# A change to a kernel

A Trainium2 kernel in raw Bass. Each change is traced through the code before it is run; then its result is given, and at the end why.

## The inputs

From the reference program:

~~~python
kernel_name = 'mk_adaln_ffn_d1_seqx_r4_3c47a5'
_drawn_inputs = setup_inputs
def setup_inputs(seed: int=0):
    np.random.seed(seed)
    _w = jnp.asarray
    def _rec_inputs():
        import jax
        import jax.numpy as jnp
        _rk = jax.random.key(seed)
        x = -7.109e-05 + 0.9999 * jax.random.normal(jax.random.fold_in(_rk, 1), (64, 64, 1024), jnp.float32)
        _lenS = 64 - jax.random.randint(jax.random.fold_in(_rk, 7), (64,), 0, max(1, 64 // 4) + 1, jnp.int32)
        _lenS2 = 64 - jax.random.randint(jax.random.fold_in(_rk, 8), (64,), 0, max(1, 64 // 4) + 1, jnp.int32)
        itok_B_0_15 = jax.random.randint(jax.random.fold_in(_rk, 11), (64,), 0, 16, jnp.int32)
        return (x, itok_B_0_15)
    x, itok_B_0_15 = _rec_inputs()
    def _L0_cond_setup():
        import jax, jax.numpy as jnp
        import numpy as np
        NUM_CONDITIONS = 16
        IN_CH = 64
        OUT_CH = 64
        B = 64
        T = 1024
        key = jax.random.key(seed)
        k_x, k_w, k_c = jax.random.split(key, 3)
        x = jax.random.normal(k_x, (B, IN_CH, T), dtype=jnp.float32)
        bound = float(np.sqrt(6.0 / IN_CH))
        weights = jax.random.uniform(k_w, (NUM_CONDITIONS, IN_CH, OUT_CH), dtype=jnp.float32, minval=-bound, maxval=bound)
        condition = jax.random.randint(k_c, (B,), 0, NUM_CONDITIONS, dtype=jnp.int64)
        return {'x': x, 'weights': weights, 'condition': condition}
    _L0_cond_all = _L0_cond_setup()
    _L0_cond_in = {k: v for k, v in _L0_cond_all.items() if k in ('weights',)}
    del _L0_cond_all
    def _L0_ffn_setup():
        import jax, jax.numpy as jnp
        import numpy as np
        import math
        B, S, IN, OUT = (4, 512, 1024, 1024)
        E, R, K = (8, 64, 128)
        SCALE = 64.0 / 64.0
        MULTIPLIER = 1.0
        key = jax.random.key(seed)
        ks = jax.random.split(key, 6)
        return {'x': jax.random.normal(ks[0], (B, S, IN), jnp.float32), 'W_org': jax.random.normal(ks[1], (OUT, IN), jnp.float32) * 0.02, 'lora_down': jax.random.normal(ks[2], (E, IN, R), jnp.float32) * 0.02, 'lora_up': jax.random.normal(ks[3], (E, R, OUT), jnp.float32) * 0.02, 'lora_keys': jax.random.normal(ks[4], (E, K), jnp.float32), 'Wq': jax.random.normal(ks[5], (K, IN), jnp.float32) * 0.02}
    _L0_ffn_all = _L0_ffn_setup()
    _L0_ffn_in = {k: v for k, v in _L0_ffn_all.items() if k in ('W_org', 'lora_down', 'lora_up', 'lora_keys', 'Wq')}
    del _L0_ffn_all
    return {'x': x, 'itok_B_0_15': itok_B_0_15, 'L0_cond_weights': _L0_cond_in['weights'], 'L0_ffn_W_org': _L0_ffn_in['W_org'], 'L0_ffn_lora_down': _L0_ffn_in['lora_down'], 'L0_ffn_lora_up': _L0_ffn_in['lora_up'], 'L0_ffn_lora_keys': _L0_ffn_in['lora_keys'], 'L0_ffn_Wq': _L0_ffn_in['Wq']}
def setup_inputs(seed=0):
    import zlib
    import numpy as np
    out = dict(_drawn_inputs(seed))
    spreads = {}
    factors = {'L0_ffn_lora_keys': 8.0, 'L0_ffn_Wq': 8.0}
    for name, (base, spread) in spreads.items():
        noise = np.random.default_rng([zlib.crc32(name.encode()), seed]).standard_normal(out[name].shape)
        drawn = base * np.exp(spread * noise) if base else spread * noise
        out[name] = jnp.asarray(drawn.astype(out[name].dtype))
    for name, factor in factors.items():
        out[name] = (out[name] * factor).astype(out[name].dtype)
    return out
~~~

## The kernel

This version passes the check below. Parts that the changes do not touch are left out, as marked.

~~~python
from contextlib import ExitStack
import concourse.bass as bass
from concourse import mybir
P = 128
F32 = mybir.dt.float32
F32R = mybir.dt.float32r
I32 = mybir.dt.int32
ALU = mybir.AluOpType
ACT = mybir.ActivationFunctionType
AX = mybir.AxisListType
PASSES = ((0, 0), (1, 0), (0, 1))
P1, P2, P6, P7, P5, P3, P4 = range(7)
# ... lines 13 to 24 left out
):
    B, C, IN = x.shape
    NCOND = cond_w.shape[0]
    OUT = w_org.shape[0]
    E, _, R = lora_down.shape
    K = wq.shape[0]
    ER = E * R
    BT = P // C
    T = B // BT
    NQ = T // 4
    NP = T // 2
    KC = IN // P
    EC = ER // P
    OC = OUT // P
    N = 512
    BQ = 4 * BT
    DP = 4
# ... lines 42 to 47 left out
    down_v = lora_down.rearrange("(n a) (k p) r -> n p (a k) r", n=DP, k=KC)
# ... lines 49 to 53 left out
    with ExitStack() as ctx:
# ... lines 55 to 58 left out
        def sem(name):
            return ctx.enter_context(nc.semaphore(name))
        tu = [at(f"tu_{s}", 28672 * n, [P, NS, 2, N], F32R) for n, s in enumerate("hl")]
        down = [at(f"down_{s}", 57344 + 16384 * n, [P, KC, ER], F32R) for n, s in enumerate("hl")]
        yq = [at(f"yq_{s}", 90112 + 16384 * n, [P, KC, N], F32R) for n, s in enumerate("hl")]
        y_full = at("y_full", 122880, [P, 8, 4, P])
# ... lines 65 to 69 left out
        wq_raw = at("wq_raw", 172032, [P, IN])
# ... lines 71 to 94 left out
        ident = small("ident", [P, P])
        ones_r = small("ones_r", [P, P], F32R)
        gate = small("gate", [P, E, KC])
        keys_sb = small("keys_sb", [E, K])
        keys_t = small("keys_t", [K, E])
# ... lines 100 to 113 left out
        h_ps = psum("h_ps", [P, 2, N])
        x_ps = psum("x_ps", [P, 2, N])
        w_ps = psum("w_ps", [P, 2, N])
        keys_ps = h_ps[:, 0, 0:E]
        gate_ps = h_ps[:, 1, 128:128 + KC * E].rearrange("p (k e) -> p k e", e=E)
        scores = h_ps[:, 1, 0:2 * BQ * E]
        cond_loaded = sem("cond_loaded")
        keys_loaded = sem("keys_loaded")
        x_loaded = [sem(f"x_loaded_{i}") for i in range(4)]
        cw_loaded = [sem(f"cw_loaded_{i}") for i in range(4)]
        down_loaded = [sem(f"down_loaded_{n}") for n in range(DP)]
        wq_loaded = sem("wq_loaded")
        up_loaded = [sem(f"up_loaded_{n}") for n in range(EC)]
# ... lines 127 to 135 left out
        keys_turned = sem("keys_turned")
        keys_ready = sem("keys_ready")
        gate_done = sem("gate_done")
        gate_ready = sem("gate_ready")
        down_hi = sem("down_hi")
        down_lo = [sem(f"down_lo_{n}") for n in range(DP)]
# ... lines 142 to 144 left out
        tu_lo_pool = sem("tu_lo_pool")
        y_done = sem("y_done")
# ... lines 147 to 155 stand in the diff
        z_lo = sem("z_lo")
        scores_done = sem("scores_done")
        scores_ready = sem("scores_ready")
# ... lines 159 to 164 left out
        h_done = sem("h_done")
        g_ready = sem("g_ready")
# ... lines 167 to 172 left out
        r4_ready = sem("r4_ready")
        c11_ready = sem("c11_ready")
        c12_ready = sem("c12_ready")
# ... lines 176 to 200 left out
        def raw_piece(n):
            return down_raw[n][:, :].rearrange("p (a k r) -> p a k r", a=EP, k=KC)
# ... lines 203 to 232 left out
        def _(sp):
            def load_x(t):
                i = t % 4
                if t >= 4:
                    sp.wait_ge(y_done, 2 * (t - 3))
                sp.dma_start(x_sb[:, i, :], x_v[t, :, :]).then_inc(x_loaded[i], 16)
            def load_cw(t):
                i = t % 4
                if t >= 4:
                    sp.wait_ge(cw_ready, t - 3)
# ... lines 243 to 248 stand in the diff
                t, r = n // 2, n % 2
                sp.wait_ge(*copied(n))
                sp.dma_start(y_dram[t // 2, :, 4 * r:4 * r + 4, t % 2, :],
                             y_full[:, n % 8, :, :]).then_inc(y_stored[n % 8], 16)
            def store_r(j, b, ready):
                sp.wait_ge(ready, j + 1)
                sp.dma_start(r_dram[j, :, b, :], blk[j % 2][:, b, :]).then_inc(r_stored[j % 2], 16)
            def load_org(c):
                if c < 4:
                    sp.wait_ge(y_done, 2 * (T - 3 + c))
                else:
                    sp.wait_ge(org_turned, 2 * (c - 3))
                sp.dma_start(x_sb[:, c % 4, :], org_v[c]).then_inc(org_loaded[c % 4], 16)
            def load_yb(p):
                for n in range(4 * p, 4 * p + 4):
                    sp.wait_ge(y_stored[n % 8], 16 * (n // 8 + 1))
# ... lines 265 to 271 left out
            def load_xb(p, h):
                sp.dma_start(blkx[:, h, :, :].rearrange("p n s -> p (n s)"), x_rows[p, h]).then_inc(xb_loaded[h], 16)
            def store_out(p, b, added):
                sp.wait_ge(x_added, 4 * p + added)
                h, n = b // 2, b % 2
                sp.dma_start(out_rows[p, h][:, n * N:(n + 1) * N], blk[p % 3][:, b, :]).then_inc(out_stored[p % 3], 16)
            load_x(0)
            load_x(1)
            sp.wait_ge(cond_loaded, 16)
            sp.wait_ge(first_steps, 1)
            load_cw(0)
# ... lines 283 to 303 stand in the diff
                load_cw(t)
                load_x(t)
            for q in range(NQ):
                j0, j1 = 2 * q, 2 * q + 1
# ... lines 308 to 323 left out
                if q == NQ - 1:
                    for s in (P1, P2, P4):
                        sp.wait_ge(ga_hi[s], NP - 1)
                        sp.wait_ge(ga_lo[s], NP - 1)
                    for s in range(4):
                        sp.wait_ge(s_ready[s], NP - 1)
# ... lines 330 to 346 left out
            for p in range(NP):
                store_out(p, 0, 1)
                store_out(p, 3, 2)
                if p + 2 < NP:
                    if p == 0:
                        sp.wait_ge(tb_hi, 7)
                        sp.wait_ge(tb_lo, 7)
                    else:
                        sp.wait_ge(out_stored[(p - 1) % 3], 64 * ((p - 1) // 3 + 1))
                    load_r(p + 2)
                    for n in (P1, P2, P4):
                        sp.wait_ge(ba_hi[n], p + 1)
                        sp.wait_ge(ba_lo[n], p + 1)
                    for n in range(4):
                        sp.wait_ge(bs_ready[n], p + 1)
# ... lines 362 to 367 left out
                    load_xb(p + 1, 1)
            for i in range(3):
# ... lines 370 to 381 stand in the diff
                if t >= 3:
                    pool.wait_ge(y_done, 2 * (t - 2))
                pool.tensor_copy(cws[:, t % 3, :, :, :],
                                 cw_sb[:, i, :, :].rearrange("p b (d h) -> p b h d", h=2)).then_inc(cw_ready, 1)
            def split_up(n, hi):
                pool.wait_ge(tu_hi, hi)
                pool.tensor_tensor(tu[1][:, n, :, :], TU[n], tu[0][:, n, :, :], ALU.subtract).then_inc(tu_lo_pool, 1)
            def split_down(n):
                pool.wait_ge(down_loaded[n], 16)
                pool.wait_ge(down_hi, n + 1)
                pool.tensor_tensor(down_piece(1, n), raw_piece(n), down_piece(0, n),
                                   ALU.subtract).then_inc(down_lo[n], 1)
# ... lines 394 to 400 left out
            pool.memset(ident[:, :], 0.0).then_inc(first_steps, 1)
            pool.memset(ones_r[:, :].bitcast(F32), 1.0).then_inc(first_steps, 1)
            pool.wait_ge(first_steps, 2)
            pool.affine_select(out=ident[:, :], in_=ident[:, :], compare_op=ALU.not_equal, fill=1.0,
                               base=0, pattern=[[-1, P]], channel_multiplier=1).then_inc(first_steps, 1)
# ... lines 406 to 432 stand in the diff
                add_x(p, 1, o12_ready)
# ... lines 434 to 441 stand in the diff
                for b in range(BT):
                    which = act.value_load(cond_sb[0:1, BT * t + b:BT * t + b + 1], min_val=0, max_val=NCOND - 1)
                    act.dma_start(cw_sb[b * C:(b + 1) * C, t % 4, b, :], cond_w[which, :, :]).then_inc(cw_loaded[t % 4], 16)
            def copy_y(n):
# ... lines 446 to 453 stand in the diff
                t, r = n // 2, n % 2
# ... lines 455 to 462 stand in the diff
            def split_z(q):
                act.wait_ge(z_ready, q + 1)
                copy(zs[:, 0, :], z[:, :], z_hi)
            def exps(q):
                act.wait_ge(sdiff_ready, q + 1)
                nc.scalar.activation(sexp[:, :, :], sdiff[:, :, :], ACT.Exp,
                                     scale=1.0 / (C * float(K) ** 0.5)).then_inc(sexp_ready, 1)
            def hi_block(j, n, h, c):
                act.wait_ge(g_ready, EC * (j // 2) + 2 * c + 2)
                if j == 0 and n == P1:
                    act.wait_ge(down_lo[2], 1)
                    act.wait_ge(down_lo[3], 1)
# ... lines 475 to 477 left out
            def hi_sum(j, n, s):
                act.wait_ge(s_ready[s], j + 1)
                if j >= 1:
                    act.wait_ge(up_done[n], j)
                copy(g_slot(0, n), g_sum(s), ga_hi[n])
            def take_r(j, b, after, ready):
                act.wait_ge(up_done[after], j + 1)
                if j < 2:
                    act.wait_ge(tu_hi, 6 + j)
                    act.wait_ge(tu_lo, 4 + j)
                else:
                    act.wait_ge(r_stored[j % 2], 64 * (j // 2))
                copy(blk[j % 2][:, b, :], x_ps[:, j % 2, :], ready)
            def split_up(n, value):
                act.wait_ge(tu_sum, value)
                copy(tu[0][:, n, :, :], TU[n], tu_hi)
            def split_org(n):
                copy(tb[0][n][:, :, :], TBF[n], tb_hi)
# ... lines 496 to 503 stand in the diff
                if c < 4:
                    copy(org_f[0][0][:, :, c * P:(c + 1) * P], y_ps[:, 0, :].rearrange("p (k n) -> p k n", k=4), org_a)
                else:
                    act.wait_ge(org_turned, 2 * c + 2)
                    copy(org_f[1][1][:, :, (c - 4) * P:(c - 3) * P],
# ... lines 509 to 514 left out
            def b_hi_sum(p, n, s):
# ... lines 516 to 518 left out
                copy(b_slot(0, n), b_sum(s), ba_hi[n])
            act.dma_start(cond_sb[:, :], cond_v).then_inc(cond_loaded, 16)
            act.dma_start(keys_sb[:, :], lora_keys).then_inc(keys_loaded, 16)
            act.wait_ge(cond_loaded, 16)
# ... lines 523 to 554 stand in the diff
                else:
                    take_org(0)
                if q == 0:
                    for m in range(EC):
# ... lines 559 to 564 stand in the diff
                else:
                    take_org(1)
                hi_block(j0, P1, 0, 0)
                hi_sum(j0, P7, 2)
                if q == 0:
                    split_up(P3, 0)
                if more:
                    copy_y(n + 4)
                    copy_y(n + 5)
                else:
                    take_org(2)
# ... lines 576 to 584 stand in the diff
                hi_block(j0, P2, 0, 1)
                if more:
                    copy_y(n + 7)
# ... lines 588 to 638 stand in the diff
                take_r(j1, 3, P5, r4_ready)
                if more:
                    split_y(n + 7)
                else:
                    act.wait_ge(up_done[P7], NP)
                    b_hi_block(0, P1, 0, 0)
                take_r(j1, 1, P3, c12_ready)
            act.wait_ge(up_done[P4], NP)
# ... lines 647 to 670 left out
        def _(dve):
            def sub(dst, a, b, done):
                nc.vector.tensor_tensor(dst, a, b, ALU.subtract).then_inc(done, 1)
            def add(dst, a, b, done):
                nc.vector.tensor_tensor(dst, a, b, ALU.add).then_inc(done, 1)
            def copy_y(n):
                dve.wait_ge(y_done, n + 1)
                nc.vector.tensor_copy(y_full[:, n % 8, :, :],
                                      y_bank(n).rearrange("p (k n) -> p k n", k=4)).then_inc(y_copied_dve, 1)
# ... lines 680 to 693 stand in the diff
                sub(down_piece(1, n), raw_piece(n), down_piece(0, n), down_lo[n])
            def gate_sums(q):
                dve.wait_ge(y_summed, 8 * q + 8)
                nc.vector.tensor_tensor(yg[:, :, :, :],
                                        ysum[:, :, :].rearrange("p k b -> p b k").unsqueeze(2).to_broadcast([P, BQ, E, KC]),
                                        gate[:, :, :].unsqueeze(1).to_broadcast([P, BQ, E, KC]),
                                        ALU.mult).then_inc(yg_ready, 1)
                dve.wait_ge(yg_ready, q + 1)
                if q >= 1:
                    dve.wait_ge(z_hi, q)
                nc.vector.tensor_reduce(z[:, :].rearrange("p (b e) -> p b e", b=BQ), yg[:, :, :, :], AX.X,
                                        ALU.add).then_inc(z_ready, 1)
            def split_z(q):
                dve.wait_ge(z_ready, q + 1)
                dve.wait_ge(z_hi, q + 1)
                sub(zs[:, 1, :], z[:, :], zs[:, 0, :], z_lo)
            def softmax_first(q):
                dve.wait_ge(scores_done, q + 1)
                nc.vector.tensor_reduce(ssb[:, :, :].rearrange("p b e -> p (b e)"),
                                        scores.rearrange("p (h n) -> p n h", h=2), AX.X,
                                        ALU.add).then_inc(scores_ready, 1)
                dve.wait_ge(scores_ready, q + 1)
                nc.vector.tensor_reduce(smax[:, :], ssb[:, :, :], AX.X, ALU.max).then_inc(smax_ready, 1)
                dve.wait_ge(smax_ready, q + 1)
                nc.vector.tensor_tensor(sdiff[:, :, :], ssb[:, :, :],
                                        smax[:, :].unsqueeze(2).to_broadcast([P, BQ, E]),
                                        ALU.subtract).then_inc(sdiff_ready, 1)
            def softmax_last(q):
# ... lines 722 to 732 left out
            def scale_h(q, m):
                dve.wait_ge(coef_ready, 2 * q + 2)
                dve.wait_ge(h_done, EC * q + m + 1)
                if q == 0 and m == 0:
                    dve.wait_ge(down_lo[0], 1)
                    dve.wait_ge(down_lo[1], 1)
                if q >= 1:
# ... lines 740 to 746 stand in the diff
            def sum_1(j):
                dve.wait_ge(g_ready, EC * (j // 2) + 4)
                if j >= 1:
                    dve.wait_ge(ga_hi[P5], j)
                    dve.wait_ge(ga_lo[P5], j)
# ... lines 752 to 759 left out
            def sum_3(j):
                dve.wait_ge(g_ready, EC * (j // 2) + 2)
                if j >= 1:
                    dve.wait_ge(ga_hi[P7], j)
                    dve.wait_ge(ga_lo[P7], j)
                sub(g_sum(2), g_block(j, 0, 0), g_block(j, 1, 0), s_ready[2])
            def sum_4(j):
                dve.wait_ge(s_ready[1], j + 1)
                if j >= 1:
                    dve.wait_ge(ga_hi[P3], j)
                    dve.wait_ge(ga_lo[P3], j)
                sub(g_sum(3), g_block(j, 0, 1), g_sum(1), s_ready[3])
            def lo_block(j, n, h, c):
                dve.wait_ge(ga_hi[n], j + 1)
                dve.wait_ge(g_ready, EC * (j // 2) + 2 * c + 2)
                sub(g_slot(1, n), g_block(j, h, c), g_slot(0, n), ga_lo[n])
            def lo_sum(j, n, s):
                dve.wait_ge(ga_hi[n], j + 1)
                dve.wait_ge(s_ready[s], j + 1)
                sub(g_slot(1, n), g_sum(s), g_slot(0, n), ga_lo[n])
            def end_c11(j):
                dve.wait_ge(up_done[P2], j + 1)
                dve.wait_ge(r1_ready, j + 1)
                add(blk[j % 2][:, 0, :], w_ps[:, 0, :], blk[j % 2][:, 0, :], c11_ready)
            def end_c22(j):
                dve.wait_ge(up_done[P7], j + 1)
                dve.wait_ge(r4_ready, j + 1)
                add(blk[j % 2][:, 3, :], w_ps[:, 1, :], blk[j % 2][:, 3, :], c22_ready)
            def end_c21(j):
                dve.wait_ge(up_done[P4], j + 1)
                dve.wait_ge(r2_ready, j + 1)
                add(blk[j % 2][:, 2, :], w_ps[:, 1, :], blk[j % 2][:, 2, :], c21_ready)
            def split_up(n, value):
                dve.wait_ge(tu_hi, value)
                sub(tu[1][:, n, :, :], TU[n], tu[0][:, n, :, :], tu_lo)
            def split_org(n, value):
                dve.wait_ge(tb_hi, value)
                sub(tb[1][n][:, :, :], TBF[n], tb[0][n][:, :, :], tb_lo)
# ... lines 798 to 804 stand in the diff
                                      y_ps[:, 1, :].rearrange("p (k n) -> p k n", k=4)).then_inc(org_b, 1)
            def sum_org(c):
                cols = slice((c - 4) * P, (c - 3) * P)
                dve.wait_ge(org_turned, 2 * c + 1)
                dve.wait_ge(tb_lo, 1)
                b12 = y_ps[:, 0, :].rearrange("p (k n) -> p k n", k=4)
                sub(org_f[0][0][:, :, cols], b12, org_f[0][0][:, :, cols], t1_part)
                dve.wait_ge(org_c, c - 3)
                sub(org_f[0][1][:, :, cols], org_f[1][1][:, :, cols], b12, t3_part)
            def b_sum_1(p):
                dve.wait_ge(yb_loaded[p % 2], 32 * (p // 2 + 1))
                if p >= 1:
                    dve.wait_ge(ba_hi[P5], p)
                    dve.wait_ge(ba_lo[P5], p)
# ... lines 819 to 833 left out
            def b_sum_4(p):
                dve.wait_ge(bs_ready[1], p + 1)
                if p >= 1:
                    dve.wait_ge(ba_hi[P3], p)
                    dve.wait_ge(ba_lo[P3], p)
# ... lines 839 to 855 left out
            def end_o22(p):
                dve.wait_ge(base_done[P7], p + 1)
                dve.wait_ge(b4_ready, p + 1)
                add(blk[p % 3][:, 3, :], w_ps[:, 1, :], blk[p % 3][:, 3, :], o22_ready)
            def end_o21(p):
# ... lines 861 to 916 stand in the diff
                else:
                    take_org(2)
                if q == 0:
# ... lines 920 to 925 stand in the diff
                sum_1(j0)
                sum_2(j0)
                lo_block(j0, P2, 0, 1)
# ... lines 929 to 938 stand in the diff
                    sub(U21, U21, U22, tu_sum)
# ... lines 940 to 984 stand in the diff
            end_c21(NP - 1)
            b_lo_block(0, P2, 0, 1)
            split_org(P3, 3)
# ... lines 988 to 1028 left out
        def _(pe):
            def make_y(n):
# ... lines 1031 to 1038 left out
                elif n >= 8:
                    pe.wait_ge(*copied(n - 2))
                for k in range(4):
                    col = (4 * r + k) * P
                    mm = nc.tensor.matmul(y_bank(n)[:, k * P:(k + 1) * P], x_sb[:, i, col:col + P],
# ... lines 1044 to 1074 stand in the diff
                pe.wait_ge(ga_hi[n], j + 1)
                pe.wait_ge(ga_lo[n], j + 1)
                if j == 0:
                    pe.wait_ge(tu_hi, built)
                    if n in (P2, P3):
# ... lines 1080 to 1082 left out
                for e in range(2):
                    for i, (s, w) in enumerate(PASSES):
                        mm = nc.tensor.matmul(bank, ga[s][:, n, e, :], tu[w][:, n, e, :],
                                              start=(first and e == 0 and i == 0), stop=(e == 1 and i == 2),
                                              skip_group_check=True)
                mm.then_inc(up_done[n], 1)
            def up_1(j):
                if j >= 2:
                    pe.wait_ge(c12_ready, j - 1)
# ... lines 1092 to 1112 left out
            def turn_org(c):
# ... lines 1114 to 1123 left out
                for a in range(2):
                    for k in range(4):
                        col = (4 * a + k) * P
                        mm = nc.tensor.transpose(y_ps[:, a, k * P:(k + 1) * P], x_sb[:, c % 4, col:col + P], ident[:, :])
                    mm.then_inc(org_turned, 1)
            def base_product(p, n, bank, first, built):
# ... lines 1130 to 1134 left out
                for k in range(4):
                    for i, (s, w) in enumerate(PASSES):
                        mm = nc.tensor.matmul(bank, ba[s][n][:, k, :], tb[w][n][:, k, :],
                                              start=(first and k == 0 and i == 0), stop=(k == 3 and i == 2),
                                              skip_group_check=True)
                mm.then_inc(base_done[n], 1)
            def base_1(p):
# ... lines 1142 to 1145 left out
                else:
                    pe.wait_ge(c12_ready, NP)
# ... lines 1148 to 1163 left out
            def base_5(p):
                pe.wait_ge(b2_ready, p + 1)
                base_product(p, P5, x_ps[:, p % 2, :], False, 6)
            def base_3(p):
                pe.wait_ge(b4_ready, p + 1)
                base_product(p, P3, x_ps[:, p % 2, :], False, 3)
            def base_4(p):
# ... lines 1171 to 1200 stand in the diff
                    turn_org(4)
                up_6(j0)
                up_7(j0)
                if not more:
                    turn_org(5)
                up_5(j0)
                up_1(j1)
                if not more:
                    turn_org(6)
                up_3(j0)
                up_4(j0)
# ... lines 1212 to 1219 stand in the diff
                up_3(j1)
                up_4(j1)
# ... lines 1222 to 1249 left out
~~~

## The check

Each version is built for the chip and then run in the instruction-level simulator with its race detector on. The run must end, and the outputs must be finite and agree with the reference within bounds. A version can fail by a data race, a semaphore race, a deadlock, NaN or inf, wrong values, a read of memory that it has not written, or a refusal by the build. The simulator fills memory that was never written with NaN and refuses most reads of bytes that still belong to an earlier tile.

## Change 1, to the kernel above

~~~diff
--- before.py
+++ after.py
@@ -147,9 +147,9 @@
         y_copied = sem("y_copied")
         y_copied_dve = sem("y_copied_dve")
         y_summed = sem("y_summed")
-        y_hi = sem("y_hi")
-        y_lo_dve = sem("y_lo_dve")
-        y_lo_pool = sem("y_lo_pool")
+        y_hi = [sem(f"y_hi_{r}") for r in range(2)]
+        y_lo = [sem(f"y_lo_{r}") for r in range(2)]
+        h_part = sem("h_part")
         yg_ready = sem("yg_ready")
         z_ready = sem("z_ready")
         z_hi = sem("z_hi")
@@ -243,6 +243,8 @@
                 for b in range(BT):
                     which = sp.value_load(cond_sb[0:1, BT * t + b:BT * t + b + 1], min_val=0, max_val=NCOND - 1)
                     sp.dma_start(cw_sb[b * C:(b + 1) * C, i, b, :], cond_w[which, :, :]).then_inc(cw_loaded[i], 16)
+            def load_down(n):
+                sp.dma_start(raw_piece(n).rearrange("p a k r -> p (a k) r"), down_v[n]).then_inc(down_loaded[n], 16)
             def load_up(n):
                 sp.dma_start(up_raw[:, n, :, :].rearrange("p h s -> p (h s)"), up_v[n]).then_inc(up_loaded[n], 16)
             def store_y(n):
@@ -283,21 +285,25 @@
             load_x(2)
             load_cw(2)
             load_x(3)
+            load_down(0)
+            load_down(1)
             sp.dma_start(wq_raw[:, :], wq).then_inc(wq_loaded, 16)
             load_cw(4)
             load_x(4)
+            load_down(2)
+            load_down(3)
             store_y(0)
             store_y(1)
+            load_cw(5)
+            load_x(5)
             load_up(0)
+            load_up(1)
             store_y(2)
             store_y(3)
-            load_up(1)
-            load_cw(5)
-            load_x(5)
+            load_up(2)
+            load_up(3)
             store_y(4)
             store_y(5)
-            load_up(2)
-            load_up(3)
             store_y(6)
             store_y(7)
             for t in (6, 7):
@@ -370,12 +376,10 @@
                 sp.wait_ge(out_stored[i], 64 * ((NP - 1 - i) // 3 + 1))
         @block.gpsimd
         def _(pool):
-            def split_y(n):
-                t = n // 2
-                i = t % 4
-                pool.wait_ge(y_hi, n + 1)
-                pool.tensor_tensor(yq[1][:, 4:8, i * P:(i + 1) * P], y_full[:, n % 8, :, :],
-                                   yq[0][:, 4:8, i * P:(i + 1) * P], ALU.subtract).then_inc(y_lo_pool, 1)
+            def split_y(t):
+                pool.wait_ge(y_hi[1], t + 1)
+                pool.tensor_tensor(yq[1][:, 4:8, t * P:(t + 1) * P], y_full[:, 2 * t + 1, :, :],
+                                   yq[0][:, 4:8, t * P:(t + 1) * P], ALU.subtract).then_inc(y_lo[1], 1)
             def turn_cw(t):
                 i = t % 4
                 pool.wait_ge(cw_loaded[i], 16 * BT * (t // 4 + 1))
@@ -406,27 +410,23 @@
             turn_cw(0)
             turn_cw(1)
             turn_cw(2)
-            split_y(1)
             turn_cw(3)
-            split_y(3)
             turn_cw(4)
-            split_y(5)
-            split_y(7)
+            split_down(1)
+            for t in range(4):
+                split_y(t)
             turn_cw(5)
-            split_down(1)
-            turn_cw(6)
             split_down(2)
             split_down(3)
             for q in range(NQ - 1):
                 if q == 0:
+                    turn_cw(6)
                     split_up(P2, 2)
                     turn_cw(7)
                     split_up(P3, 3)
                 else:
                     for m in range(4):
                         turn_cw(4 * (q + 1) + m)
-                for i in range(4):
-                    split_y(8 * (q + 1) + 2 * i + 1)
             for p in range(NP):
                 add_x(p, 0, o11_ready)
                 add_x(p, 3, o22_ready)
@@ -434,8 +434,6 @@
                 add_x(p, 2, o21_ready)
         @block.scalar
         def _(act):
-            def load_down(n):
-                act.dma_start(raw_piece(n).rearrange("p a k r -> p (a k) r"), down_v[n]).then_inc(down_loaded[n], 16)
             def copy(dst, src, done):
                 nc.scalar.activation(dst, src, ACT.Copy).then_inc(done, 1)
             def load_cw(t):
@@ -446,8 +444,8 @@
                 t, r = n // 2, n % 2
                 act.wait_ge(y_done, n + 1)
                 if n >= 8:
-                    act.wait_ge(y_summed, n - 7)
-                    act.wait_ge((y_lo_dve, y_lo_pool)[r], t - 3)
+                    act.wait_ge(y_summed, max(n - 7, 8))
+                    act.wait_ge(y_lo[r], t - 3)
                     act.wait_ge(y_stored[n % 8], 16 * (n // 8))
                 copy(y_full[:, n % 8, :, :], y_bank(n).rearrange("p (k n) -> p k n", k=4), y_copied)
             def split_y(n):
@@ -455,8 +453,8 @@
                 i = t % 4
                 act.wait_ge(*copied(n))
                 if n >= 8:
-                    act.wait_ge(h_done, EC * (n // 8))
-                copy(yq[0][:, 4 * r:4 * r + 4, i * P:(i + 1) * P], y_full[:, n % 8, :, :], y_hi)
+                    act.wait_ge(*((h_part, n // 8) if r == 0 else (h_done, EC * (n // 8))))
+                copy(yq[0][:, 4 * r:4 * r + 4, i * P:(i + 1) * P], y_full[:, n % 8, :, :], y_hi[r])
             def split_down(n):
                 act.wait_ge(down_loaded[n], 16)
                 copy(down_piece(0, n), raw_piece(n), down_hi)
@@ -496,8 +494,8 @@
             def take_org(c):
                 act.wait_ge(org_turned, 2 * c + 1)
                 if c == 0:
-                    act.wait_ge(y_lo_dve, T)
-                    act.wait_ge(y_lo_pool, T)
+                    act.wait_ge(y_lo[0], T)
+                    act.wait_ge(y_lo[1], T)
                     act.wait_ge(y_summed, 2 * T)
                     for n in range(8):
                         act.wait_ge(y_stored[n], 16 * NQ)
@@ -523,32 +521,25 @@
             act.wait_ge(first_steps, 1)
             load_cw(1)
             load_cw(3)
-            load_down(0)
-            load_down(1)
             copy_y(0)
             split_y(0)
-            split_y(1)
             copy_y(2)
             split_y(2)
-            split_y(3)
-            split_down(0)
             copy_y(4)
             split_y(4)
-            split_y(5)
-            load_down(2)
+            split_down(0)
             copy_y(6)
             split_y(6)
-            split_y(7)
-            load_down(3)
             split_down(1)
-            split_z(0)
+            for t in range(4):
+                split_y(2 * t + 1)
             split_down(2)
-            exps(0)
             split_down(3)
             for q in range(NQ):
                 j0, j1 = 2 * q, 2 * q + 1
                 n = 8 * (q + 1)
                 more = q < NQ - 1
+                split_z(q)
                 if more:
                     copy_y(n)
                     copy_y(n + 1)
@@ -559,6 +550,7 @@
                         act.wait_ge(up_loaded[m], 16)
                     split_up(P1, 0)
                     split_up(P2, 0)
+                exps(q)
                 if more:
                     copy_y(n + 2)
                     copy_y(n + 3)
@@ -576,9 +568,11 @@
                 if q == 0:
                     split_up(P6, 3)
                     split_up(P7, 3)
-                if q == 0:
                     split_up(P5, 3)
                 if more:
+                    split_y(n)
+                    split_y(n + 2)
+                    split_y(n + 4)
                     copy_y(n + 6)
                 else:
                     take_org(3)
@@ -588,51 +582,43 @@
                 hi_sum(j0, P6, 1)
                 hi_sum(j0, P5, 0)
                 take_r(j0, 0, P1, r1_ready)
-                hi_sum(j0, P3, 3)
-                if more:
-                    split_y(n)
-                    if q == 0:
-                        split_up(P4, 4)
+                if more:
+                    split_y(n + 6)
                 else:
                     act.wait_ge(org_a, 4)
                     split_org(P1)
                 hi_block(j1, P1, 0, 0)
+                hi_sum(j0, P3, 3)
+                if q == 0:
+                    split_up(P4, 4)
                 take_r(j0, 2, P6, r2_ready)
                 hi_block(j0, P4, 1, 1)
-                if more:
-                    split_y(n + 1)
-                else:
+                if not more:
                     take_org(4)
+                take_r(j0, 3, P5, r4_ready)
                 hi_sum(j1, P6, 1)
-                take_r(j0, 3, P5, r4_ready)
-                if more:
-                    split_y(n + 2)
-                    split_z(q + 1)
-                else:
+                if not more:
                     take_org(5)
                 hi_block(j1, P2, 0, 1)
                 take_r(j1, 0, P1, r1_ready)
                 hi_sum(j1, P5, 0)
+                take_r(j0, 1, P3, c12_ready)
+                if more:
+                    split_y(n + 1)
+                hi_sum(j1, P7, 2)
                 if more:
                     split_y(n + 3)
-                take_r(j0, 1, P3, c12_ready)
-                hi_sum(j1, P7, 2)
-                if more:
-                    split_y(n + 4)
                 else:
                     take_org(6)
                     act.wait_ge(org_b, 4)
                     split_org(P2)
                 hi_sum(j1, P3, 3)
                 take_r(j1, 2, P6, r2_ready)
-                if more:
-                    split_y(n + 5)
-                else:
+                if not more:
                     take_org(7)
                 hi_block(j1, P4, 1, 1)
                 if more:
-                    split_y(n + 6)
-                    exps(q + 1)
+                    split_y(n + 5)
                 else:
                     act.wait_ge(org_c, 4)
                     split_org(P3)
@@ -680,14 +666,17 @@
             def sum_y(n):
                 t, r = n // 2, n % 2
                 dve.wait_ge(*copied(n))
+                if n >= 8:
+                    dve.wait_ge(yg_ready, n // 8)
                 nc.vector.tensor_reduce(ysum[:, 4 * r:4 * r + 4, BT * (t % 4):BT * (t % 4) + BT],
                                         y_full[:, n % 8, :, :].rearrange("p k (b d) -> p k b d", b=BT),
                                         AX.X, ALU.add).then_inc(y_summed, 1)
             def split_y(n):
-                i = (n // 2) % 4
-                dve.wait_ge(y_hi, n + 1)
-                sub(yq[1][:, 0:4, i * P:(i + 1) * P], y_full[:, n % 8, :, :],
-                    yq[0][:, 0:4, i * P:(i + 1) * P], y_lo_dve)
+                t, r = n // 2, n % 2
+                i = t % 4
+                dve.wait_ge(y_hi[r], t + 1)
+                sub(yq[1][:, 4 * r:4 * r + 4, i * P:(i + 1) * P], y_full[:, n % 8, :, :],
+                    yq[0][:, 4 * r:4 * r + 4, i * P:(i + 1) * P], y_lo[r])
             def split_down(n):
                 dve.wait_ge(down_loaded[n], 16)
                 dve.wait_ge(down_hi, n + 1)
@@ -740,7 +729,7 @@
                     for n in ((P1,), (P2, P4))[m // 2]:
                         dve.wait_ge(ga_hi[n], 2 * q)
                 nc.vector.tensor_tensor(g32[:, :, m, :].rearrange("p w (b d) -> p w b d", d=C),
-                                        h_ps[:, m % 2, :].rearrange("p (w b d) -> p w b d", w=2, d=C),
+                                        (x_ps, h_ps)[m // 2][:, m % 2, :].rearrange("p (w b d) -> p w b d", w=2, d=C),
                                         coef[:, m, :].rearrange("p (w b) -> p w b", w=2).unsqueeze(3).to_broadcast(
                                             [P, 2, BQ // 2, C]),
                                         ALU.mult).then_inc(g_ready, 1)
@@ -798,7 +787,7 @@
             def take_org(c):
                 dve.wait_ge(org_turned, 2 * c + 2)
                 if c == 0:
-                    dve.wait_ge(y_lo_pool, T)
+                    dve.wait_ge(y_lo[1], T)
                     for n in range(8):
                         dve.wait_ge(y_stored[n], 16 * NQ)
                 nc.vector.tensor_copy(org_f[1][0][:, :, c * P:(c + 1) * P],
@@ -861,56 +850,57 @@
                 dve.wait_ge(base_done[P4], p + 1)
                 dve.wait_ge(b2_ready, p + 1)
                 add(blk[p % 3][:, 2, :], w_ps[:, 1, :], blk[p % 3][:, 2, :], o21_ready)
+            dve.wait_ge(keys_turned, 1)
+            nc.vector.tensor_copy(keys_t[:, :], keys_ps).then_inc(keys_ready, 1)
             for i in range(4):
                 copy_y(2 * i + 1)
                 split_y(2 * i)
-                if i == 1:
+                if i == 2:
                     split_down(0)
-                elif i < 3:
-                    sum_y(2 * i)
-            dve.wait_ge(keys_turned, 1)
-            nc.vector.tensor_copy(keys_t[:, :], keys_ps).then_inc(keys_ready, 1)
-            for n in (1, 2, 3, 5, 6, 7):
+            for n in range(8):
                 sum_y(n)
             dve.wait_ge(gate_done, 1)
             nc.vector.tensor_copy(gate[:, :, :].rearrange("p e k -> p k e"), gate_ps).then_inc(gate_ready, 1)
             dve.wait_ge(gate_ready, 1)
-            gate_sums(0)
-            split_z(0)
-            softmax_first(0)
-            softmax_last(0)
             for q in range(NQ):
                 j0, j1 = 2 * q, 2 * q + 1
                 n = 8 * (q + 1)
                 more = q < NQ - 1
                 if q > 0:
                     end_c21(j0 - 1)
-                scale_h(q, 0)
+                gate_sums(q)
+                if q > 0:
+                    split_y(n - 3)
+                    split_y(n - 1)
+                split_z(q)
                 if more:
                     sum_y(n)
                     sum_y(n + 1)
                 else:
                     take_org(0)
-                scale_h(q, 1)
-                sum_3(j0)
-                lo_block(j0, P1, 0, 0)
-                lo_sum(j0, P7, 2)
                 if q == 0:
                     split_up(P1, 1)
                     dve.wait_ge(tu_lo, 1)
                     sub(U11, U12, U11, tu_sum)
+                softmax_first(q)
+                softmax_last(q)
+                scale_h(q, 0)
+                scale_h(q, 1)
                 if more:
                     sum_y(n + 2)
                     sum_y(n + 3)
                 else:
                     take_org(1)
+                sum_3(j0)
+                lo_block(j0, P1, 0, 0)
+                lo_sum(j0, P7, 2)
+                sum_3(j1)
                 if q == 0:
                     dve.wait_ge(tu_sum, 1)
                     sub(U12, U22, U12, tu_sum)
                     dve.wait_ge(tu_lo_pool, 2)
                     dve.wait_ge(tu_sum, 2)
                     sub(U22, U22, U11, tu_sum)
-                scale_h(q, 2)
                 if more:
                     sum_y(n + 4)
                     sum_y(n + 5)
@@ -920,6 +910,11 @@
                     split_up(P6, 4)
                     split_up(P7, 5)
                     split_up(P5, 6)
+                if more:
+                    split_y(n)
+                    split_y(n + 2)
+                    split_y(n + 4)
+                scale_h(q, 2)
                 scale_h(q, 3)
                 if not more:
                     take_org(3)
@@ -929,10 +924,10 @@
                 lo_sum(j0, P6, 1)
                 sum_4(j0)
                 lo_sum(j0, P5, 0)
-                end_c11(j0)
                 if more:
                     sum_y(n + 6)
                     sum_y(n + 7)
+                end_c11(j0)
                 lo_sum(j0, P3, 3)
                 if q == 0:
                     dve.wait_ge(tu_sum, 3)
@@ -940,45 +935,35 @@
                     split_up(P4, 7)
                 lo_block(j1, P1, 0, 0)
                 if more:
-                    split_y(n)
+                    split_y(n + 6)
                 else:
                     split_org(P1, 1)
                 sum_1(j1)
                 sum_2(j1)
-                sum_3(j1)
                 lo_block(j0, P4, 1, 1)
-                if more:
-                    gate_sums(q + 1)
-                else:
+                if not more:
                     sum_org(4)
                 end_c22(j0)
                 lo_sum(j1, P6, 1)
                 lo_block(j1, P2, 0, 1)
-                if more:
-                    split_z(q + 1)
-                else:
+                sum_4(j1)
+                if not more:
                     sum_org(5)
-                sum_4(j1)
+                end_c21(j0)
                 lo_sum(j1, P5, 0)
                 if more:
-                    split_y(n + 2)
-                end_c21(j0)
+                    split_y(n + 1)
                 lo_sum(j1, P7, 2)
+                if more:
+                    split_y(n + 3)
+                else:
+                    sum_org(6)
+                end_c11(j1)
+                lo_sum(j1, P3, 3)
+                lo_block(j1, P4, 1, 1)
                 if not more:
-                    sum_org(6)
-                lo_sum(j1, P3, 3)
-                if more:
-                    split_y(n + 4)
-                    softmax_first(q + 1)
-                end_c11(j1)
-                lo_block(j1, P4, 1, 1)
-                if more:
-                    split_y(n + 6)
-                else:
                     sum_org(7)
                 end_c22(j1)
-                if more:
-                    softmax_last(q + 1)
             split_org(P2, 2)
             dve.wait_ge(up_done[P7], NP)
             b_lo_block(0, P1, 0, 0)
@@ -1044,31 +1029,44 @@
                                           cws[:, t % 3, :, :, :].rearrange("p b h d -> p (b h d)"),
                                           start=True, stop=True)
                 mm.then_inc(y_done, 1)
-            def make_h(q, m):
-                if m == 1:
-                    pe.wait_ge(gate_ready, 1)
-                    pe.wait_ge(scores_ready, q + 1)
-                if EC * q + m >= 2:
-                    pe.wait_ge(g_ready, EC * q + m - 1)
-                if q == 0:
-                    pe.wait_ge(down_hi, m + 1)
-                    pe.wait_ge(down_lo[m], 1)
+            def make_h(q, a, r):
+                bank = (x_ps, h_ps)[a]
+                pe.wait_ge(y_hi[r], 4 * q + 4)
+                pe.wait_ge(y_lo[r], 4 * q + 4)
+                if r == 0:
+                    if a == 0:
+                        pe.wait_ge(c12_ready, 2 * q)
+                    else:
+                        pe.wait_ge(scores_ready, q + 1)
+                        pe.wait_ge(g_ready, EC * q)
+                for m in range(2):
+                    if q == 0 and r == 0:
+                        pe.wait_ge(down_hi, 2 * a + m + 1)
+                        pe.wait_ge(down_lo[2 * a + m], 1)
+                    col = (2 * a + m) * P
+                    for k in range(4 * r, 4 * r + 4):
+                        for i, (s, w) in enumerate(PASSES):
+                            mm = nc.tensor.matmul(bank[:, m, :], down[w][:, k, col:col + P], yq[s][:, k, :],
+                                                  start=(k == 0 and i == 0), stop=(k == KC - 1 and i == 2),
+                                                  skip_group_check=True)
+                    if r == 1:
+                        mm.then_inc(h_done, 1)
+                if a == 1 and r == 0:
+                    mm.then_inc(h_part, 1)
+            def make_gate():
+                pe.wait_ge(keys_ready, 1)
+                pe.wait_ge(wq_loaded, 16)
                 for k in range(KC):
-                    if m == 0 and k == 0:
-                        pe.wait_ge(y_hi, 8 * q + 7)
-                        pe.wait_ge(y_lo_dve, 4 * q + 4)
-                    if m == 0 and k == 4:
-                        pe.wait_ge(y_hi, 8 * q + 8)
-                        pe.wait_ge(y_lo_pool, 4 * q + 4)
-                    for i, (s, w) in enumerate(PASSES):
-                        mm = nc.tensor.matmul(h_ps[:, m % 2, :], down[w][:, k, m * P:(m + 1) * P], yq[s][:, k, :],
-                                              start=(k == 0 and i == 0), stop=(k == KC - 1 and i == 2))
-                mm.then_inc(h_done, 1)
+                    mm = nc.tensor.matmul(gate_ps[:, k, :], wq_raw[:, k * P:(k + 1) * P], keys_t[:, :],
+                                          start=True, stop=True)
+                mm.then_inc(gate_done, 1)
             def make_scores(q):
                 pe.wait_ge(z_hi, q + 1)
                 pe.wait_ge(z_lo, q + 1)
                 if q >= 1:
                     pe.wait_ge(g_ready, EC * q)
+                else:
+                    pe.wait_ge(gate_ready, 1)
                 nc.tensor.matmul(scores, ones_r[:, :], zs[:, :, :].rearrange("p h n -> p (h n)"),
                                  start=True, stop=True).then_inc(scores_done, 1)
             def up_product(j, n, bank, first, built):
@@ -1171,30 +1169,27 @@
                 pe.wait_ge(o22_ready, p + 1)
                 base_product(p, P4, w_ps[:, 1, :], False, 7)
             pe.wait_ge(first_steps, 4)
+            pe.wait_ge(keys_loaded, 16)
+            nc.tensor.transpose(keys_ps, keys_sb[:, :], ident[0:E, 0:E]).then_inc(keys_turned, 1)
             for n in range(8):
                 make_y(n)
-                if n == 3:
-                    pe.wait_ge(keys_loaded, 16)
-                    nc.tensor.transpose(keys_ps, keys_sb[:, :], ident[0:E, 0:E]).then_inc(keys_turned, 1)
-            pe.wait_ge(keys_ready, 1)
-            pe.wait_ge(wq_loaded, 16)
-            for k in range(KC):
-                mm = nc.tensor.matmul(gate_ps[:, k, :], wq_raw[:, k * P:(k + 1) * P], keys_t[:, :],
-                                      start=True, stop=True)
-            mm.then_inc(gate_done, 1)
             for q in range(NQ):
                 j0, j1 = 2 * q, 2 * q + 1
                 n = 8 * (q + 1)
                 more = q < NQ - 1
-                for m in range(EC):
-                    make_h(q, m)
-                    if q == 0 and m == 0:
-                        make_scores(0)
-                    if more:
-                        make_y(n + 2 * m)
-                        make_y(n + 2 * m + 1)
-                    else:
-                        turn_org(m)
+                for a in range(2):
+                    for r in range(2):
+                        m = 2 * a + r
+                        make_h(q, a, r)
+                        if m == 0 and q == 0:
+                            make_gate()
+                        if m == 1:
+                            make_scores(q)
+                        if more:
+                            make_y(n + 2 * m)
+                            make_y(n + 2 * m + 1)
+                        else:
+                            turn_org(m)
                 up_1(j0)
                 up_2(j0)
                 if not more:
@@ -1212,8 +1207,6 @@
                 if not more:
                     turn_org(7)
                 up_6(j1)
-                if more:
-                    make_scores(q + 1)
                 up_2(j1)
                 up_5(j1)
                 up_7(j1)
~~~

### Trace

1. Hunks in order.
 - Semaphores: `y_hi`, `y_lo_dve`, `y_lo_pool` become `y_hi[2]`, `y_lo[2]`, plus `h_part`.
 - SP: takes over `load_down`; `load_up`, `load_cw(5)`, `load_x(5)` move.
 - Pool: `split_y` only for t 0..3; `turn_cw(6)` moves.
 - Act: `copy_y`, `split_y`, `take_org` waits; preamble and loop reordered.
 - DVE: `sum_y` waits `yg_ready`; `split_y` serves both halves; `scale_h` reads `x_ps` for m 0,1; gate and softmax work moves to the loop head.
 - PE: `make_h(q, a, r)` halves the contraction and uses `x_ps` for a=0; keys transpose, gate and scores move.

2. Semaphore names. Is `y_lo[1]` raced by two engines? Pool adds 1..4 in `split_y(t)`; DVE adds from `split_y(9)`. That waits `y_hi[1]` >= 5; Act's fifth increment waits `h_done` >= 4, set by `make_h(0,1,1)`, reached only after `pe.wait_ge(y_lo[r], 4 * q + 4)` = 4. All Pool increments are met first, so the counts are ordered. `y_lo[0]` is DVE only, `y_hi` Act only, `h_part` PE only.

3. SP preamble. `load_cw(4)` waits `cw_ready` 1, `load_x(4)` waits `y_done` 2; neither needs down pieces 2,3. `load_down` carried no wait before. `load_cw(5)` waits `cw_ready` 2 and `load_x(5)` waits `y_done` 4. `store_y(0..7)` need the eight first copies only. `load_up` has no wait in either version; the `up_raw` address is left out.

4. First tiles. Act does evens, then `split_down(0)`, `split_down(1)`, then odd splits. DVE's `split_down(0)` waits `down_hi` 1, supplied after Act's `split_y(4)`, which needs only its own copy. Pool's `split_down(1)` follows `turn_cw(4)` (`y_done` >= 4) and waits `down_hi` 2. `make_h(0,0,0)` needs `down_hi` 1 and 2, `down_lo[0]`, `down_lo[1]`, and four of `y_hi[0]` and `y_lo[0]`: all available.

5. Could `make_h(0,0,0)` overwrite a y tile in `x_ps`? `y_bank` is left out. An even tile is copied by Act before `y_hi[0]` reaches 4. An odd tile is copied by DVE before its `split_y(6)`, whose increment makes `y_lo[0]` 4; VectorE's queue is strict FIFO per the Trainium skill's PSUM page. Either placement is covered.

6. `h_ps` bank sharing. Keys transpose goes to bank 0; `make_gate` waits `keys_ready`. Gate and scores both use bank 1: scores at q=0 wait `gate_ready`, later wait `g_ready` 4q. `make_h(q,1,0)` waits `scores_ready` q+1. Writers and DVE reads of that bank are ordered.

7. `x_ps` as the first h bank pair. For q=1 `pe.wait_ge(c12_ready, 2 * q)` is 2, so j=0,1 have had their last copy (r1, r2, r4, then c12 in Act order for each bank). After it, `scale_h(q,0)` and `(q,1)` read; `up_1(j0)` and `up_1(j1)` write later, gated by `ga_hi[P1]`, whose `hi_block` waits `g_ready` 4q+2. That is both scale reads. The half-group stays open across `make_scores` and `make_y`; tiles n >= 8 wait `copied(n - 2)`, a two-bank cycle matching `y_ps`, so its bits are not cleared. Start fires only at k=0, i=0, once per bank; the PSUM page's single first matmul per bank holds.

8. yq reuse. Even halves of the next group are overwritten after `h_part` q+1, incremented on the last matmul of `make_h(q,1,0)`; matmuls complete in order (TensorE page), so a=0 r=0 reads are finished too. Odd halves wait `h_done` 4(q+1). DVE's low writes follow `y_hi`. At q=3 the counts are the same form.

9. `y_full` and `ysum`. `max(n-7, 8)` gives 8 at n=8..15 and 9 at n=16; sums now run ascending, so 9 covers tile 8. `y_lo[r]` >= t-3 is 1 at n=8 and 5 at n=16, the fifth low split of that half, namely tile 8. `sum_y(8)` waits `yg_ready` 1, and `gate_sums(0)` precedes it; no cycle.

10. Loop head for q=1. DVE: `end_c21(1)`, `gate_sums(1)` after `y_summed` 16, `split_y(13)`, `split_y(15)`, `split_z`. Act issued those high copies at the end of q=0, needing `h_done` 4. Act's `split_z(1)` waits `z_ready` 2 and answers `z_hi`. PE: `make_h(1,0,0)`, y 16,17, `make_h(1,0,1)` with `y_lo[1]` 8, scores. DVE's `sum_y(16)` and `(17)` need tiles PE issues before scores. `exps(1)` sits before `copy_y(18)`, and its `sdiff` needs nothing later. `make_h(1,1,0)` needs `scores_ready` 2: given.

11. Does early `sum_3(j1)` deadlock or clobber? It waits `ga_hi[P7]` and `ga_lo[P7]` >= j1. Act's `hi_sum(j0,P7,2)` precedes its next DVE dependence, and `lo_sum(j0,P7,2)` is directly before on DVE. The shown readers of `g_sum(2)` are those two; `sum_2` is left out.

12. q=0 tu chain. Act's P6,P7,P5 wait `tu_sum` 3; DVE's third sub waits `tu_lo_pool` 2, Pool's P2 and P3, with `turn_cw(7)` between (`y_done` >= 10, reached after scores). P3's high copy follows Act's `hi_sum(0,P7)`. Then `split_up(P4,4)` waits DVE's fourth sum, after `lo_sum(0,P3,3)`, whose Act half precedes it. `take_r(0,...)` wants `tu_hi` 6, `tu_lo` 4: both earlier.

13. Last q. `take_org(0)` on both engines waits `y_lo[1]` = T; DVE makes the final two before `split_z`. `turn_org(0..3)` index 2a+r. `turn_org(5)` needs Act's `take_org(4)` and DVE's `sum_org(4)`; both precede their waits on r4 consumers. Act's r4 copy now comes before `hi_sum(j1,P6)`, needing `up_5(j0)`, which follows `turn_org(5)`; no cycle. `sum_org(5)` precedes DVE's `end_c21(j0)`, which needs `up_4(j0)` after `turn_org(6)`; satisfied. `sum_org(6)` precedes `end_c11(j1)`, needing `up_2(j1)` after `turn_org(7)`. `take_org(7)` precedes `hi_block(j1,P4)`, then `sum_org(7)`, then `end_c22`: consistent.

14. Softmax state. `split_z(q)` on Act rewrites `zs` after `z_ready` q+1, which follows DVE's `scores_done` q, so PE has read the old one. `sdiff` is rewritten after `softmax_last(q-1)` in DVE order.

15. Weighing: no fault followed. The riskiest access is the first h product in `x_ps`, closed by `c12_ready` 2q and by the DVE order behind `y_lo[0]`. Left-out bank and address lines leave some doubt. The forecast is a pass.

Verdict before the run: it passes the check (chance of passing: 80 in 100).

### Result

The version passed the check. It also gave the right result on a Trainium2 chip.

## Why change 1 passed

A near version read memory that it had not written, or went out of bounds:

~~~text
RuntimeError: Attempt to read data for psum tensor h_ps (id: 2) accessed memory that's partially uninitialized
~~~

From that version to this one:

~~~diff
--- before.py
+++ after.py
@@ -585,6 +585,4 @@
                 if more:
                     split_y(n + 6)
-                    if q == 0:
-                        split_up(P4, 4)
                 else:
                     act.wait_ge(org_a, 4)
@@ -592,4 +590,6 @@
                 hi_block(j1, P1, 0, 0)
                 hi_sum(j0, P3, 3)
+                if q == 0:
+                    split_up(P4, 4)
                 take_r(j0, 2, P6, r2_ready)
                 hi_block(j0, P4, 1, 1)
@@ -730,5 +730,5 @@
                         dve.wait_ge(ga_hi[n], 2 * q)
                 nc.vector.tensor_tensor(g32[:, :, m, :].rearrange("p w (b d) -> p w b d", d=C),
-                                        h_ps[:, m % 2, :].rearrange("p (w b d) -> p w b d", w=2, d=C),
+                                        (x_ps, h_ps)[m // 2][:, m % 2, :].rearrange("p (w b d) -> p w b d", w=2, d=C),
                                         coef[:, m, :].rearrange("p (w b) -> p w b", w=2).unsqueeze(3).to_broadcast(
                                             [P, 2, BQ // 2, C]),
@@ -942,7 +942,7 @@
                 sum_2(j1)
                 lo_block(j0, P4, 1, 1)
-                end_c22(j0)
                 if not more:
                     sum_org(4)
+                end_c22(j0)
                 lo_sum(j1, P6, 1)
                 lo_block(j1, P2, 0, 1)
~~~

The easiest place to break is the pairing of the product's PSUM tensor with its reader. `make_h(q, a, r)` now writes `bank = (x_ps, h_ps)[a]`, with columns `(2 * a + m) * P`. Blocks 0 and 1 therefore land in `x_ps`, blocks 2 and 3 in `h_ps`. `scale_h` follows with `(x_ps, h_ps)[m // 2][:, m % 2, :]`, the same tensor and bank. The wait `h_done >= EC * q + m + 1` matches, because `make_h` increments `h_done` once per m in its r == 1 half.

The near version kept `h_ps[:, m % 2, :]` for every m. Its `scale_h(0, 0)` can run once `h_done` is 1 and its `coef_ready` and `down_lo` waits are met, before `make_h(0, 1, 0)` need have written anything. By then bank 0 of `h_ps` need hold only the keys transpose, columns 0 to 7, yet the read spans 512 columns. The message names `h_ps` and "partially uninitialized"; it names no instruction, so `scale_h(0, 0)` is the likely reader. The rule is the check's refusal of unwritten reads. In the kernel before the change, all four products went to `h_ps[:, m % 2, :]`, so the same read was right.

For q >= 1, reuse of `x_ps` by `make_h` is held by `pe.wait_ge(c12_ready, 2 * q)` on the writing side.

The trace in hindsight. The forecast was right. Step 7 decided it, placing the first two products in `x_ps` with `scale_h` reading them there, though it did not check the index `m // 2` against `a`. Step 7 is false in "stays open across `make_scores`": scores run after `make_h(q, 0, 1)` has closed both `x_ps` groups and before the `h_ps` groups start. Step 4 is false in "Act does evens, then `split_down(0)`": Act runs `split_down(0)` after `split_y(4)` and before `copy_y(6)`, so of the two pieces only `split_down(1)` follows all the evens. Step 12 is false in "reached after scores": `y_done` 10 comes with `make_y(9)`, issued after `make_h(0, 0, 0)` and before `make_scores(0)`. Steps 5, 7, 11 and 13 rested partly on left-out lines: `y_bank`, `up_1`, `sum_2` and the waits of `turn_org`. The pass settles those doubts for the simulator, and the separate chip run gave the right result.

To carry over. When a product is moved to another PSUM tensor, check each reader's tensor and bank index against the writer's for every block, and what else has written the old bank by the time the reader's semaphore is met.
